# A change to a kernel

A Trainium2 kernel in Tile. Each change is traced through the code before it is run; then its result is given, and at the end why.

## The inputs

The reference program's inputs, by name, type and shape:

~~~text
L0_attn_x: float32 [8, 256, 128]
L0_attn_Wq: float32 [1024, 128]
L0_attn_Wk: float32 [1024, 128]
L0_attn_Wv: float32 [2048, 128]
L0_attn_Wb: float32 [16, 128]
L0_attn_Wa: float32 [16, 128]
L0_attn_A_log: float32 [16]
L0_attn_dt_bias: float32 [16]
L0_attn_Wo: float32 [128, 2048]
L0_attn_conv_q: float32 [1024, 4]
L0_attn_conv_k: float32 [1024, 4]
L0_attn_conv_v: float32 [2048, 4]
L0_ffn_weight: float32 [128, 128]
L1_attn_wq: float32 [128, 128]
L1_attn_wk: float32 [32, 128]
L1_attn_wv: float32 [32, 128]
L1_attn_wo: float32 [128, 128]
L1_ffn_Wr: float32 [8, 128]
L1_ffn_Wg: float32 [8, 512, 128]
L1_ffn_Wu: float32 [8, 512, 128]
L1_ffn_Wd: float32 [8, 128, 512]
~~~

## The kernel

This version passes the check below. Parts that the changes do not touch are left out, as marked.

~~~python
from contextlib import ExitStack
import numpy as np
import concourse.bass as bass
import concourse.tile as tile
from concourse import mybir
from concourse._compat import with_exitstack
F32 = mybir.dt.float32
I32 = mybir.dt.int32
AF = mybir.ActivationFunctionType
ALU = mybir.AluOpType
AX = mybir.AxisListType
PSUM = bass.MemoryType.PSUM
DRAM = bass.MemoryType.DRAM
P = 128
B, T, D = 8, 256, 128
NT = B * T // P
H, DK, DV, KW = 16, 64, 128, 4
C = 64
NC = T // C
NPR = H // 2
HP = NPR // 2
NH = NPR // HP
S32 = 32
# ... lines 24 to 33 stand in the diff
N_CONST = C_LE64 + 1
def constants():
    r = np.arange(P)
    row, col = r[:, None], r[None, :]
    same = row // C == col // C
    c = np.zeros((P, N_CONST, P), np.float32)
    c[:, C_ID] = row == col
    c[:, C_LE] = same & (row <= col)
    c[:, C_GT] = same & (row > col)
    c[:, C_ONE] = same
    c[:, C_CAUSAL + 1] = np.where(col <= row, 0.0, NEG)
    c[:, C_LE64, :C] = row % C <= col[:, :C]
    c[:, C_LE64, C : C + 2] = r[:, None] // C == np.arange(2)
    for h in range(2):
        for i in range(HP):
            c[S32 * i + h, C_LE64, C + S32 + HP * h + i] = 1.0
    eye = np.tile(np.eye(S32, dtype=np.float32).reshape(1, S32, S32), (P, 1, 1))
# ... lines 51 to 70 stand in the diff
    while parts:
        for part in list(parts):
            try:
                next(part)
            except StopIteration:
                parts.remove(part)
        yield
@with_exitstack
def block_kernel(ctx: ExitStack, tc: tile.TileContext, a, out):
    nc = tc.nc
    mm = nc.tensor.matmul
    cp = ctx.enter_context(tc.tile_pool(name="const", bufs=1))
    x_in = a["x"].rearrange("(n p) d -> p n d", p=P)
    x_out = out.rearrange("(n p) d -> p n d", p=P)
    dram = ctx.enter_context(tc.tile_pool(name="dram", bufs=1, space=DRAM))
    x1 = dram.tile([P, NT, D], F32, name="x1")
    xTd = dram.tile([P, NT * P], F32, name="xTd")
    cst = cp.tile([P, N_CONST, P], F32, name="cst")
    nc.scalar.dma_start(cst, a["cst"])
    wab = cp.tile([P, 2, 2 * NPR], F32, name="wab")
    nc.scalar.dma_start(wab, a["wab"].rearrange("d p g i -> d p (g i)"))
    gate = cp.tile([P, 2, NPR], F32, name="gate")
    for j, name in enumerate(("A_log", "dt_bias")):
        for par in range(2):
            nc.scalar.dma_start(gate[C * par : C * par + C, j, :], a[name][par].partition_broadcast(C))
    conv = cp.tile([P, 32, KW], F32, name="conv")
    nc.sync.dma_start(conv, a["conv"])
    def const(i):
        return cst[:, i, :]
    ident, le, gt, ones = const(C_ID), const(C_LE), const(C_GT), const(C_ONE)
    le64 = const(C_LE64)[:, :C]
    heads = const(C_LE64)[:, C : C + S32]
    pick = const(C_LE64)[:, C + S32 : C + S32 + 2 * HP].rearrange("p (h i) -> p h i", h=2)
    epsln = cp.tile([P, 1], F32, name="epsln")
    nc.gpsimd.memset(epsln, 1e-5)
    def over_heads(m):
# ... lines 107 to 131 stand in the diff
    shape = [P, NBC, NPR]
    la = wp.tile(shape, F32, name="la")
    beta = wp.tile(shape, F32, name="beta")
    pin = wp.tile(shape, F32, name="pin")
    dec = wp.tile(shape, F32, name="dec")
    pend = wp.tile(shape, F32, name="pend")
    wo = wp.tile([P, H, D], F32, name="wo")
    with tc.tile_pool(name="g_ln", bufs=2) as lp, tc.tile_pool(name="g_lp", bufs=4, space=PSUM) as pp:
        x = lp.tile([P, NT, D], F32, name="x", bufs=1)
        xT = lp.tile([P, NT * P], F32, name="xT", bufs=1)
        for q in range(4):
            nc.sync.dma_start(x[:, 4 * q : 4 * q + 4, :], x_in[:, 4 * q : 4 * q + 4, :])
# ... lines 144 to 150 stand in the diff
            for par in range(2):
                rows = slice(C * par, C * par + C)
                mm(ps[rows, t, :], xT[:, t * C : (t + 1) * C], wab[:, par, :], start=True, stop=True)
        z = lp.tile(shape, F32, tag="rla", name="gate_z")
        e = lp.tile(shape, F32, tag="dm", name="gate_e")
        u = lp.tile(shape, F32, tag="rla", name="gate_u")
        r = lp.tile(shape, F32, tag="dm", name="gate_r")
        negA = wp.tile([P, NPR], F32, name="negA")
        def over_chunks(v):
            return v.unsqueeze(1).to_broadcast(shape)
        nc.vector.tensor_tensor(z, ps[:, :, 0:NPR], over_chunks(gate[:, 1, :]), ALU.add)
        nc.scalar.activation(beta, ps[:, :, NPR : 2 * NPR], AF.Exp, scale=-1.0)
        nc.vector.tensor_scalar(beta, beta, 1.0, None, ALU.add)
        nc.vector.reciprocal(beta, beta)
        nc.vector.tensor_scalar(beta, beta, 2.0, None, ALU.mult)
        nc.vector.scalar_tensor_tensor(e, z, -1.0, z, ALU.mult, ALU.min)
        nc.scalar.activation(e, e, AF.Exp)
        nc.scalar.activation(negA, gate[:, 0, :], AF.Exp)
        nc.vector.tensor_scalar(negA, negA, -1.0, None, ALU.mult)
        nc.vector.tensor_scalar(u, e, 1.0, None, ALU.add)
        nc.vector.scalar_tensor_tensor(e, u, -1.0, e, ALU.add, ALU.subtract)
        nc.vector.reciprocal(r, u)
        nc.vector.tensor_tensor(e, e, r, ALU.mult)
        nc.scalar.activation(u, u, AF.Ln)
        nc.vector.tensor_tensor(u, u, e, ALU.subtract)
        nc.vector.scalar_tensor_tensor(u, z, 0.0, u, ALU.max, ALU.add)
        nc.vector.tensor_tensor(la, u, over_chunks(negA), ALU.mult)
        for lhsT, dst, name in ((le, pin, "pin"), (gt, dec, "dec"), (ones, pend, "pend")):
            ps = pp.tile(shape, F32, tag="ps", name=f"{name}ps")
            mm(ps, lhsT, la, start=True, stop=True)
            nc.scalar.activation(dst, ps, AF.Exp)
    with (
        gx,
        tc.tile_pool(name="g_s", bufs=2) as sp,
        tc.tile_pool(name="g_b", bufs=2) as bp,
        tc.tile_pool(name="g_g", bufs=2) as gp,
        tc.tile_pool(name="g_d", bufs=2, space=DRAM) as dp,
        tc.tile_pool(name="g_pa", bufs=2, space=PSUM) as pa,
        tc.tile_pool(name="g_pb", bufs=2, space=PSUM) as pb,
        tc.tile_pool(name="g_pc", bufs=1, space=PSUM) as pc,
        tc.tile_pool(name="g_pp", bufs=3, space=PSUM) as pp,
    ):
        mts = [wp.tile([P, NH, NC, HP, C], F32, name=f"mt{i}") for i in range(2)]
        for m in mts:
            nc.gpsimd.memset(m, 0.0)
        def projected(xT, step, i0, i1, dst, tag):
            w = sp.tile([P, 2, P], F32, tag="w", name=f"w{tag}", bufs=6)
            nc.sync.dma_start(w, a["wqkv"][step])
            ps = pa.tile([P, 2, T], F32, tag="pa", name=f"proj{tag}")
# ... lines 200 to 225 left out
        def rows(h):
            return slice(C * h, C * h + C)
        def quad(h, k):
            return slice(C * h + S32 * k, C * h + S32 * k + S32)
        def channels(b, kq):
            xT = bp.tile([P, T], F32, tag="xT", name=f"xT{b}")
            nc.sync.dma_start(xT, xTd[:, b * T : (b + 1) * T])
            nrm = bp.tile([P, 2, NC, NPR], F32, tag="nrm", name=f"nrm{b}")
            for n in range(NH):
                ps = pb.tile([P, 2 * T], F32, tag="ps", name=f"nr{b}_{n}")
                for i in range(HP):
                    dst = kq[n][:, i]
# ... lines 238 to 243 left out
                nps = pb.tile([P, 2, NC, HP], F32, tag="ps", name=f"nps{b}_{n}")
# ... lines 245 to 257 left out
        def values(b, xT, vt, rn):
            for i in range(NPR):
                vT = sp.tile([P, NC, 2, C], F32, tag="vT", name=f"vT{b}_{i}")
                dst = vT.rearrange("p c h t -> p h c t")
# ... lines 262 to 266 left out
        def chunks(b, kq, nrm, mt):
            bc = slice(b * NC, (b + 1) * NC)
            small = [P, NC, NPR]
            r2 = bp.tile(small, F32, tag="r2", name=f"r2{b}")
            rn = bp.tile(small, F32, tag="rn", name=f"rn{b}")
# ... lines 272 to 280 left out
            at = {}
            for c in range(NC):
                tag = f"{b}_{c}"
                cols = slice(c * C, (c + 1) * C)
# ... lines 285 to 291 left out
                ps = pb.tile([P, NPR, C], F32, tag="ps", name=f"G{tag}")
# ... lines 293 to 297 left out
                for n in range(NH):
                    ps = pb.tile([P, HP, 2, C], F32, tag="ps", name=f"kk{tag}_{n}")
# ... lines 300 to 310 left out
                    at[c, n] = bp.tile([P, HP, C], F32, tag="at", name=f"at{tag}_{n}", bufs=16)
                    nc.vector.tensor_tensor(at[c, n], ps[:, :, 1, :], dz[:, hs], ALU.mult)
                if c > 0:
                    ps = pb.tile([P, NPR, C], F32, tag="ps", name=f"pb{tag}")
# ... lines 315 to 321 left out
            ps = pc.tile([NC * NPR, P], F32, tag="ps", name=f"nbT{b}")
# ... lines 323 to 339 left out
            tmp = gp.tile([P, S32 * S32 // 4], F32, tag="tmp", name=f"tmp{b}", bufs=1)
            for s in range(S32 - 1):
                n, m = s + 1, S32 - 1 - s
                to = tmp[:, : n * m].rearrange("p (j t) -> p j t", t=m)
# ... lines 344 to 362 left out
            for n in range(NH):
                ps = pc.tile([P, NC, HP, S32], F32, tag="ps", name=f"X{b}_{n}")
# ... lines 365 to 374 left out
                xs = gp.tile([P, NC, HP, S32], F32, tag="xs", name=f"xs{b}_{n}")
# ... lines 376 to 380 left out
                ps = pc.tile([P, NC, HP, S32], F32, tag="ps", name=f"M{b}_{n}")
# ... lines 382 to 395 left out
        def recurrence(b, kq, vt, nrm, mt, at, nbp):
            S = [None] * NH
            ss = bp.tile([P, NC, NPR], F32, tag="ss", name=f"ss{b}")
            for c in range(NC):
                for n in range(NH):
                    tag = f"{b}_{c}_{n}"
                    hs = slice(n * HP, (n + 1) * HP)
                    cols = slice(c * C, (c + 1) * C)
# ... lines 404 to 410 left out
                    ps = pp.tile([P, HP, C], F32, tag="ps", name=f"kt{tag}")
# ... lines 412 to 422 left out
                        ps = pp.tile([P, HP, C], F32, tag="ps", name=f"Y{tag}")
# ... lines 424 to 428 left out
                    ps = pp.tile([P, HP, DV], F32, tag="ps", name=f"W{tag}")
# ... lines 430 to 434 left out
                        ps = pp.tile([P, HP, DV], F32, tag="ps", name=f"Sp{tag}")
# ... lines 436 to 452 left out
                    ps = pp.tile([P, HP, DV], F32, tag="ps", name=f"O{tag}")
# ... lines 454 to 457 left out
                    nc.vector.tensor_reduce(ss[:, c, hs], sq, AX.X, ALU.add)
            eps = bp.tile([P, NC, NPR], F32, tag="eps", name=f"eps{b}")
            nc.vector.tensor_scalar(eps, nrm[:, 1], 1e-6, None, ALU.mult)
            nc.vector.scalar_tensor_tensor(ss, ss, 1.0 / DV, eps, ALU.mult, ALU.add)
            rs = bp.tile([P, NC, NPR], F32, tag="rs", name=f"rs{b}")
            rsqrt(rs, ss, f"o{b}")
            xr = bp.tile([P, 2, D], F32, tag="xr", name=f"xr{b}")
            nc.sync.dma_start(xr, x_in[:, 2 * b : 2 * b + 2, :])
            for t in range(2):
                oT = {}
                yps = pp.tile([P, D], F32, tag="ps", name=f"yps{b}_{t}")
                for n in range(NH):
                    for par in range(2):
                        c = 2 * t + par
                        hs = slice(n * HP, (n + 1) * HP)
                        o = vt[n][:, c]
                        for i in range(HP):
                            h = n * HP + i
                            nc.scalar.activation(o[:, i], o[:, i], AF.Copy, scale=rs[:, c, h : h + 1])
                        ps = pp.tile([P, HP, P], F32, tag="ps", name=f"oTps{b}_{c}_{n}")
                        for i in range(HP):
                            nc.tensor.transpose(ps[:, i, :], o[:, i, :], ident)
                        oT[par, n] = gp.tile([P, HP, P], F32, tag="oT", name=f"oT{b}_{c}_{n}", bufs=3)
                        nc.vector.tensor_copy(oT[par, n], ps)
                    for h in range(2 * HP):
                        for par in range(2):
                            mm(
                                yps[rows(par), :],
                                oT[par, n][:, h // 2, rows(h % 2)],
                                wo[:, 2 * HP * n + h, :],
                                start=(n == 0 and h == 0),
                                stop=(n == NH - 1 and h == 2 * HP - 1),
                            )
                nc.vector.tensor_tensor(xr[:, t, :], yps, xr[:, t, :], ALU.add)
            nc.sync.dma_start(x1[:, 2 * b : 2 * b + 2, :], xr)
        before = None
        for b in range(B + 1):
            if b < B:
                kq = [bp.tile([P, HP, 2, T], F32, tag="kq", name=f"kq{b}_{n}", bufs=4) for n in range(NH)]
                xT, nrm = channels(b, kq)
                mt = mts[b % 2]
                parts = chunks(b, kq, nrm, mt)
            if before:
                recurrence(*before)
            if b < B:
                vt = [bp.tile([P, NC, HP, DV], F32, tag="vt", name=f"vt{b}_{n}", bufs=4) for n in range(NH)]
                values(b, xT, vt, parts[1])
                before = (b, kq, vt, nrm, mt, parts[0], parts[2])
    with (
# ... lines 507 to 517 stand in the diff
        nc.sync.dma_start(wq, a["wq1"])
        wk = wp.tile([P, P], F32, name="wk")
        nc.sync.dma_start(wk, a["wk1"])
        wv = wp.tile([P, NKV * HD], F32, name="wv")
        nc.sync.dma_start(wv, a["wv1"])
        wo1 = wp.tile([P, GS, D], F32, name="wo1")
        nc.sync.dma_start(wo1, a["wo1"])
        sel = wp.tile([P, NKV], F32, name="sel")
        nc.sync.dma_start(sel, a["sel"])
        wr = wp.tile([P, E], F32, name="wr")
        nc.sync.dma_start(wr, a["wr"])
        rank = wp.tile([P, E], F32, name="rank")
        nc.sync.dma_start(rank, a["rank"])
        lc = wp.tile([P, N_LISTS], F32, name="lc")
        nc.sync.dma_start(lc, a["lists"])
        wg = wp.tile([P, E * DFF], F32, name="wg")
        wu = wp.tile([P, E * DFF], F32, name="wu")
        wd = wp.tile([P, E * DFF], F32, name="wd")
        for q in range(4):
            cols = slice(q * E * DFF // 4, (q + 1) * E * DFF // 4)
            nc.sync.dma_start(wg[:, cols], a["wg"][:, cols])
            nc.sync.dma_start(wu[:, cols], a["wu"][:, cols])
            nc.sync.dma_start(wd[:, cols], a["wd"][:, cols])
        sgn = wp.tile([P, D], F32, name="sgn")
        neg = wp.tile([P, D], F32, name="neg")
        nc.vector.tensor_scalar(sgn, wf, 0.0, None, ALU.is_gt)
# ... lines 544 to 668 stand in the diff
                nc.vector.tensor_tensor(cand, cand, ranks, ALU.mult)
                nc.vector.tensor_reduce(top, cand, AX.X, ALU.max)
                nc.vector.tensor_tensor(dst, cand, over_cols(top, E), ALU.is_equal)
            first_max(sc, score[0], hit[:, 0])
            nc.vector.scalar_tensor_tensor(rest, hit[:, 0], -2.0, sc, ALU.mult, ALU.add)
            first_max(rest, score[1], hit[:, 1])
            nc.vector.tensor_tensor(den, score[0], score[1], ALU.add)
# ... lines 676 to 709 stand in the diff
            nc.vector.tensor_reduce(tiles, cut, AX.X, ALU.add)
            tri = tmp("tri", [2, E, E])
            nc.vector.tensor_tensor(
                tri,
                lc[:, L_TRI : L_TRI + 2 * E * E].rearrange("p (a e f) -> p a e f", a=2, e=E),
                tiles.unsqueeze(1).unsqueeze(1).to_broadcast([P, 2, E, E]),
                ALU.mult,
# ... lines 717 to 796 stand in the diff
                hT = sp.tile([P, NF, P], F32, tag="hT", name=f"hT{tag}", bufs=3)
                nc.scalar.copy(hT, ps)
                ps = pp.tile([P, D], F32, tag="ps", name=f"o{tag}")
                for f in range(NF):
# ... lines 801 to 836 stand in the diff
    i = {k: np.asarray(v) for k, v in inputs.items()}
    def t(m):
        return np.swapaxes(m, -1, -2)
    wq1 = np.zeros((D, GS, NKV, 32), np.float32)
    wq1[..., :HD] = t(i["L1_attn_wq"]).reshape(D, NKV, GS, HD).transpose(0, 2, 1, 3)
    wk1 = np.zeros((D, NKV, 32), np.float32)
    wk1[..., :HD] = t(i["L1_attn_wk"]).reshape(D, NKV, HD)
    wo1 = np.zeros((NKV, 32, GS, D), np.float32)
    wo1[:, :HD] = t(i["L1_attn_wo"]).reshape(NKV, GS, HD, D).transpose(0, 2, 1, 3)
    sel = np.zeros((NKV, 32, NKV), np.float32)
    for g in range(NKV):
        sel[g, HD, g] = 1.0
    cst, eye = constants()
    arrays = {
        "x": i["L0_attn_x"].reshape(B * T, D),
        "cst": cst,
        "eye": eye,
        "wab": np.stack([t(i["L0_attn_Wa"]), t(i["L0_attn_Wb"])]).reshape(2, D, NPR, 2).transpose(1, 3, 0, 2),
        "A_log": i["L0_attn_A_log"].reshape(NPR, 2).T,
        "dt_bias": i["L0_attn_dt_bias"].reshape(NPR, 2).T,
        "conv": np.concatenate([i["L0_attn_conv_q"], i["L0_attn_conv_k"], i["L0_attn_conv_v"]])
        .reshape(32, P, KW)
        .transpose(1, 0, 2),
        "wqkv": np.concatenate(
            [
                np.stack([t(i["L0_attn_Wk"]).reshape(D, NPR, P), t(i["L0_attn_Wq"]).reshape(D, NPR, P)], axis=2),
                t(i["L0_attn_Wv"]).reshape(D, NPR, 2, DV),
            ],
            axis=1,
        ).transpose(1, 0, 2, 3),
        "wo": t(i["L0_attn_Wo"]).reshape(H, DV, D).transpose(1, 0, 2),
        "wf": t(i["L0_ffn_weight"]),
        "wq1": wq1.reshape(D, GS, P),
        "wk1": wk1.reshape(D, P),
        "wv1": t(i["L1_attn_wv"]),
        "wo1": wo1.reshape(P, GS, D),
        "sel": sel.reshape(P, NKV),
        "lists": lists(),
        "wr": t(i["L1_ffn_Wr"]),
        "rank": np.tile(np.arange(E, 0, -1, dtype=np.float32), (P, 1)),
        "wg": t(i["L1_ffn_Wg"]).transpose(1, 0, 2).reshape(D, E * DFF),
        "wu": t(i["L1_ffn_Wu"]).transpose(1, 0, 2).reshape(D, E * DFF),
        "wd": t(i["L1_ffn_Wd"]).reshape(E, NF, P, D).transpose(2, 0, 1, 3).reshape(P, E * DFF),
    }
    arrays = {f"in_{k}": np.ascontiguousarray(v) for k, v in arrays.items()}
    nc = bacc.Bacc("TRN2", target_bir_lowering=False, num_devices=1)
    aps = {
        k[3:]: nc.dram_tensor(k, v.shape, mybir.dt.from_np(v.dtype), kind="ExternalInput").ap()
# ... lines 885 to 891 left out
~~~

## The check

Each version is built for the chip and then run in the instruction-level simulator with its race detector on. The run must end, and the outputs must be finite and agree with the reference within bounds. A version can fail by a data race, a semaphore race, a deadlock, NaN or inf, wrong values, a read of memory that it has not written, or a refusal by the build. The simulator fills memory that was never written with NaN and refuses most reads of bytes that still belong to an earlier tile. Tile gives a tile its slot at its first write; tiles of one tag take their slots in the order in which the code first writes them, while other ready work may be reordered; a deadlock over slots is found when the kernel is built.

## Change 1, to the kernel above

~~~diff
--- before.py
+++ after.py
@@ -24,10 +24,8 @@
 NKV, GS, HD = 4, 4, 8
 E, DFF = 8, 512
 NF = DFF // P
-TG = 4
-NSEG = 2
-NS = NT // NSEG
-KT = (2 * NS * P + E * (P - 1)) // P
+TS = T // P
+LISTS = (12, 4)
 NEG = -1e30
 C_ID, C_LE, C_GT, C_ONE, C_CAUSAL = 0, 1, 2, 3, 4
 C_LE64 = C_CAUSAL + 2
@@ -51,20 +49,19 @@
     return c, eye
 L_LT, L_ONE, L_IOTA = 0, P, 2 * P
 L_ID = L_IOTA + P
-L_TRI = L_ID + 2 * NS
+L_TRI = L_ID + NT
 L_CUT = L_TRI + 2 * E * E
-N_LISTS = L_CUT + E * NS
+N_LISTS = L_CUT + NT
 def lists():
     c = np.zeros((P, N_LISTS), np.float32)
     r = np.arange(P)
     c[:, L_LT : L_LT + P] = r[:, None] < r[None, :]
     c[:, L_ONE : L_ONE + P] = 1.0
     c[:, L_IOTA : L_IOTA + P] = r[None, :]
-    c[:, L_ID : L_ID + 2 * NS] = np.tile(P * np.arange(NS)[None, :] + r[:, None], (1, 2))
+    c[:, L_ID : L_ID + NT] = P * np.arange(NT)[None, :] + r[:, None]
     e = np.arange(E)
-    tri = np.stack([e[None, :] < e[:, None], e[None, :] <= e[:, None]])
-    c[:, L_TRI : L_TRI + 2 * E * E] = tri.reshape(-1)
-    c[:, L_CUT : L_CUT + E * NS] = np.tile(P * np.arange(NS), E)
+    c[:, L_TRI : L_TRI + 2 * E * E] = np.stack([e[None, :] < e[:, None], e[None, :] <= e[:, None]]).reshape(-1)
+    c[:, L_CUT : L_CUT + NT] = P * np.arange(NT)
     return c
 def in_turns(*parts):
     parts = list(parts)
@@ -107,25 +104,18 @@
         return m.unsqueeze(1).to_broadcast([P, 4, P])
     def over_cols(v, n=P):
         return v.unsqueeze(2).to_broadcast([P, v.shape[1], n])
-    def layernorm_T(t0, dst, sp, pp, tag):
-        st = sp.tile([P, TG, 6], F32, tag="ln_st", name=f"st{tag}")
-        mv = sp.tile([P, TG, 2], F32, tag="ln_mv", name=f"mv{tag}")
-        rstd = sp.tile([P, TG], F32, tag="ln_rstd", name=f"rstd{tag}")
-        xn = sp.tile([P, TG, D], F32, tag="ln_xn", name=f"xn{tag}")
-        for j in range(TG):
-            nc.vector.bn_stats(st[:, j, :], x[:, t0 + j, :])
+    def layernorm(x, xn, sp, tag):
+        n = x.shape[1]
+        st = sp.tile([P, n, 6], F32, tag="ln_st", name=f"st{tag}")
+        mv = sp.tile([P, n, 2], F32, tag="ln_mv", name=f"mv{tag}")
+        rstd = sp.tile([P, n], F32, tag="ln_rstd", name=f"rstd{tag}")
+        for j in range(n):
+            nc.vector.bn_stats(st[:, j, :], x[:, j, :])
             nc.vector.bn_aggr(mv[:, j, :], st[:, j, :])
         nc.scalar.activation(rstd, mv[:, :, 1], AF.Sqrt, bias=epsln)
         nc.vector.reciprocal(rstd, rstd)
-        for j in range(TG):
-            nc.vector.tensor_scalar(
-                xn[:, j, :], x[:, t0 + j, :], mv[:, j, 0:1], rstd[:, j : j + 1], ALU.subtract, ALU.mult
-            )
-        ps = pp.tile([P, TG, P], F32, tag="ps", name=f"lnps{tag}")
-        for j in range(TG):
-            nc.tensor.transpose(ps[:, j, :], xn[:, j, :], ident)
-        nc.scalar.copy(dst, ps.rearrange("p n t -> p (n t)"))
-        return xn
+        for j in range(n):
+            nc.vector.tensor_scalar(xn[:, j, :], x[:, j, :], mv[:, j, 0:1], rstd[:, j : j + 1], ALU.subtract, ALU.mult)
     gx = ExitStack()
     wp = gx.enter_context(tc.tile_pool(name="g_w", bufs=1))
     NBC = B * NC
@@ -144,7 +134,12 @@
         nc.sync.dma_start(wo, a["wo"])
         for q in range(4):
             cols = slice(512 * q, 512 * (q + 1))
-            layernorm_T(4 * q, xT[:, cols], lp, pp, f"a{q}")
+            xn = lp.tile([P, 4, D], F32, tag="ln_xn", name=f"xna{q}")
+            layernorm(x[:, 4 * q : 4 * q + 4, :], xn, lp, f"a{q}")
+            ps = pp.tile([P, 4, P], F32, tag="ps", name=f"lnpsa{q}")
+            for j in range(4):
+                nc.tensor.transpose(ps[:, j, :], xn[:, j, :], ident)
+            nc.scalar.copy(xT[:, cols], ps.rearrange("p n t -> p (n t)"))
             nc.sync.dma_start(xTd[:, cols], xT[:, cols])
         ps = pp.tile([P, NBC, 2 * NPR], F32, tag="ps", name="gateps")
         for t in range(NBC):
@@ -507,11 +502,11 @@
         tc.tile_pool(name="t_w", bufs=1) as wp,
         tc.tile_pool(name="t_s", bufs=2) as sp,
         tc.tile_pool(name="t_pp", bufs=4, space=PSUM) as pp,
-        tc.tile_pool(name="t_p4", bufs=4, space=PSUM) as p4,
+        tc.tile_pool(name="t_p2", bufs=2, space=PSUM) as p2,
     ):
-        x = wp.tile([P, NT, D], F32, name="x")
-        for q in range(4):
-            nc.sync.dma_start(x[:, 4 * q : 4 * q + 4, :], x1[:, 4 * q : 4 * q + 4, :])
+        xb = [wp.tile([P, TS, D], F32, name=f"x{b}") for b in range(B)]
+        for b in range(B):
+            nc.sync.dma_start(xb[b], x1[:, TS * b : TS * b + TS, :])
         wf = wp.tile([P, D], F32, name="wf")
         nc.sync.dma_start(wf, a["wf"])
         wq = wp.tile([P, GS, P], F32, name="wq")
@@ -544,125 +539,150 @@
         nc.vector.tensor_scalar(neg, wf, 0.0, None, ALU.is_lt)
         nc.vector.tensor_tensor(sgn, sgn, neg, ALU.subtract)
         causal = cst[:, C_CAUSAL : C_CAUSAL + 2, :].rearrange("p c t -> p (c t)")
-        def add_projection(q, lhsT, rhs, name):
-            ps = pp.tile([P, TG, D], F32, tag="ps", name=f"{name}{q}")
-            for j in range(TG):
-                mm(ps[:, j, :], lhsT[:, j * P : (j + 1) * P], rhs, start=True, stop=True)
-            nc.vector.tensor_tensor(x[:, 4 * q : 4 * q + 4, :], ps, x[:, 4 * q : 4 * q + 4, :], ALU.add)
-        def sign_layer(q):
-            xT = sp.tile([P, TG * P], F32, tag="xT", name=f"xTf{q}")
-            layernorm_T(4 * q, xT, sp, pp, f"f{q}")
-            add_projection(q, xT, sgn, "sl")
-        def attention(q):
-            sign_layer(q)
+        def normed(x, tag):
+            xn = sp.tile([P, TS, D], F32, tag="xn", name=f"xn{tag}", bufs=3)
+            layernorm(x, xn, sp, tag)
+            ps = pp.tile([P, TS, P], F32, tag="ps", name=f"lnps{tag}")
+            for j in range(TS):
+                nc.tensor.transpose(ps[:, j, :], xn[:, j, :], ident)
+            xT = sp.tile([P, T], F32, tag="xT", name=f"xT{tag}", bufs=3)
+            nc.scalar.copy(xT, ps.rearrange("p n t -> p (n t)"))
+            return xn, xT
+        def scores(b, j, m0, nk, qT, kT):
+            hb = GS // nk
+            pss = [p2.tile([P, 2, hb, nk * P], F32, tag="p2", name=f"sc{b}_{j}_{m0}_{i}") for i in range(NKV // 2)]
+            for m in range(hb):
+                for g in range(NKV):
+                    rows = slice(32 * g, 32 * g + HD)
+                    mm(
+                        pss[g // 2][:, g % 2, m],
+                        qT[rows, m0 + m, j * P : (j + 1) * P],
+                        kT[rows, : nk * P],
+                        start=True,
+                        stop=True,
+                    )
+            return pss
+        def softmax(b, j, m0, nk, pss, va, av):
+            hb = GS // nk
+            mask = causal[:, (2 - nk) * P :]
+            low = sp.tile([P, NKV, hb], F32, tag="low", name=f"low{b}_{j}_{m0}")
+            aT = []
+            for g in range(NKV):
+                tag = f"{b}_{j}_{m0}_{g}"
+                sc = sp.tile([P, hb, nk * P], F32, tag="scs", name=f"scs{tag}", bufs=6)
+                for m in range(hb):
+                    lo = low[:, g, m : m + 1]
+                    nc.vector.tensor_tensor_reduce(
+                        sc[:, m], pss[g // 2][:, g % 2, m], mask, -(HD**-0.5), -NEG, ALU.add, ALU.min, lo
+                    )
+                    nc.scalar.activation(sc[:, m], sc[:, m], AF.Exp, bias=lo, scale=-1.0)
+                tp = pp.tile([P, nk, hb, P], F32, tag="ps", name=f"tp{tag}")
+                for k in range(nk):
+                    for m in range(hb):
+                        nc.tensor.transpose(tp[:, k, m, :], sc[:, m, k * P : (k + 1) * P], ident)
+                aT.append(sp.tile([P, nk, hb, P], F32, tag="aT", name=f"aT{tag}", bufs=8))
+                if g % 2:
+                    nc.vector.tensor_copy(aT[g], tp)
+                else:
+                    nc.scalar.copy(aT[g], tp)
+            for k in range(nk):
+                for g in range(NKV):
+                    mm(
+                        av[32 * g : 32 * g + 32, m0 : m0 + hb, :],
+                        va[:, k, g, :],
+                        aT[g][:, k],
+                        start=(k == 0),
+                        stop=(k == nk - 1),
+                    )
+        def finish(b, j, av, ys):
+            cx = sp.tile([P, GS, P], F32, tag="cx", name=f"cx{b}_{j}")
+            nc.scalar.copy(cx, av)
+            dn = pp.tile([P, GS, NKV], F32, tag="ps", name=f"dn{b}_{j}")
+            for m in range(GS):
+                mm(dn[:, m, :], cx[:, m, :], sel, start=True, stop=True)
+            rn = sp.tile([P, GS, NKV], F32, tag="rn", name=f"rn{b}_{j}")
+            nc.vector.reciprocal(rn, dn)
+            rd = sp.tile([P, GS, NKV, 32], F32, tag="rd", name=f"rd{b}_{j}")
+            nc.gpsimd.tensor_copy(rd, rn.unsqueeze(3).to_broadcast([P, GS, NKV, 32]))
+            db = pp.tile([P, GS, P], F32, tag="ps", name=f"db{b}_{j}")
+            for m in range(GS):
+                mm(db[:, m, :], rd[:, m].rearrange("p g r -> p (g r)"), ident, start=True, stop=True)
+            nc.vector.tensor_tensor(cx, db, cx, ALU.mult)
+            for m in range(GS):
+                mm(ys[:, j, :], cx[:, m, :], wo1[:, m, :], start=(m == 0), stop=(m == GS - 1))
+        def attention(b):
+            x = xb[b]
+            _, xT = normed(x, f"f{b}")
+            ps = pp.tile([P, TS, D], F32, tag="ps", name=f"sl{b}")
+            for j in range(TS):
+                mm(ps[:, j, :], xT[:, j * P : (j + 1) * P], sgn, start=True, stop=True)
+            nc.vector.tensor_tensor(x, ps, x, ALU.add)
             yield
-            xT = sp.tile([P, TG * P], F32, tag="xT", name=f"xTa{q}")
-            layernorm_T(4 * q, xT, sp, pp, f"t{q}")
-            qT = sp.tile([P, GS, TG * P], F32, tag="qT", name=f"qT{q}")
-            kT = sp.tile([P, TG * P], F32, tag="kT", name=f"kT{q}")
-            for m in range(GS):
-                ps = pp.tile([P, TG * P], F32, tag="ps", name=f"q1_{q}_{m}")
-                mm(ps, wq[:, m, :], xT, start=True, stop=True)
-                nc.scalar.copy(qT[:, m, :], ps)
-            ps = pp.tile([P, TG * P], F32, tag="ps", name=f"k1_{q}")
+            _, xT = normed(x, f"t{b}")
+            qT = sp.tile([P, GS, T], F32, tag="qT", name=f"qT{b}")
+            kT = sp.tile([P, T], F32, tag="kT", name=f"kT{b}")
+            for i in range(GS // 2):
+                ps = pp.tile([P, 2, T], F32, tag="ps", name=f"q1_{b}_{i}")
+                for m in range(2):
+                    mm(ps[:, m, :], wq[:, 2 * i + m, :], xT, start=True, stop=True)
+                nc.scalar.copy(qT[:, 2 * i : 2 * i + 2, :], ps)
+            ps = pp.tile([P, T], F32, tag="ps", name=f"k1_{b}")
             mm(ps, wk, xT, start=True, stop=True)
-            nc.scalar.copy(kT, ps)
-            va = sp.tile([P, TG, NKV, 32], F32, tag="va", name=f"va{q}")
+            nc.vector.tensor_copy(kT, ps)
+            va = sp.tile([P, TS, NKV, 32], F32, tag="va", name=f"va{b}")
             nc.gpsimd.memset(va, 0.0)
             nc.gpsimd.memset(va[:, :, :, HD : HD + 1], 1.0)
-            ps = pp.tile([P, TG, NKV, HD], F32, tag="ps", name=f"v1_{q}")
-            for j in range(TG):
+            ps = pp.tile([P, TS, NKV, HD], F32, tag="ps", name=f"v1_{b}")
+            for j in range(TS):
                 mm(ps[:, j], xT[:, j * P : (j + 1) * P], wv, start=True, stop=True)
             nc.vector.tensor_copy(va[:, :, :, 0:HD], ps)
-            ys = pp.tile([P, TG, D], F32, tag="ps", name=f"ao{q}")
-            for j in range(TG):
-                nk = j % 2 + 1
-                k0 = (j - j % 2) * P
-                hb = GS // nk
-                mask = causal[:, (2 - nk) * P :]
-                aT = [sp.tile([P, 2, GS, P], F32, tag=f"aT{g}", name=f"aT{q}_{j}_{g}") for g in range(NKV)]
-                low = sp.tile([P, NKV, GS], F32, tag="low", name=f"low{q}_{j}")
-                for m0 in range(0, GS, hb):
-                    pss = [p4.tile([P, hb, nk * P], F32, tag="sc", name=f"sc{q}_{j}_{m0}_{g}") for g in range(NKV)]
-                    for m in range(hb):
-                        for g in range(NKV):
-                            rows = slice(32 * g, 32 * g + HD)
-                            mm(
-                                pss[g][:, m],
-                                qT[rows, m0 + m, j * P : (j + 1) * P],
-                                kT[rows, k0 : k0 + nk * P],
-                                start=True,
-                                stop=True,
-                            )
-                    for g in range(NKV):
-                        tag = f"{q}_{j}_{m0}_{g}"
-                        sc = sp.tile([P, hb, nk * P], F32, tag="scs", name=f"scs{tag}", bufs=4)
-                        for m in range(hb):
-                            lo = low[:, g, m0 + m : m0 + m + 1]
-                            nc.vector.tensor_tensor_reduce(
-                                sc[:, m], pss[g][:, m], mask, -(HD**-0.5), -NEG, ALU.add, ALU.min, lo
-                            )
-                            nc.scalar.activation(sc[:, m], sc[:, m], AF.Exp, bias=lo, scale=-1.0)
-                        tp = pp.tile([P, nk, hb, P], F32, tag="ps", name=f"tp{tag}")
-                        for k in range(nk):
-                            for m in range(hb):
-                                nc.tensor.transpose(tp[:, k, m, :], sc[:, m, k * P : (k + 1) * P], ident)
-                        to = aT[g][:, :nk, m0 : m0 + hb]
-                        if g % 2:
-                            nc.vector.tensor_copy(to, tp)
-                        else:
-                            nc.scalar.copy(to, tp)
-                    yield
-                av = pp.tile([P, GS, P], F32, tag="ps", name=f"av{q}_{j}")
-                for k in range(nk):
-                    for g in range(NKV):
-                        mm(
-                            av[32 * g : 32 * g + 32],
-                            va[:, j - j % 2 + k, g, :],
-                            aT[g][:, k],
-                            start=(k == 0),
-                            stop=(k == nk - 1),
-                        )
-                cx = sp.tile([P, GS, P], F32, tag="cx", name=f"cx{q}_{j}")
-                nc.scalar.copy(cx, av)
-                dn = pp.tile([P, GS, NKV], F32, tag="ps", name=f"dn{q}_{j}")
-                for m in range(GS):
-                    mm(dn[:, m, :], cx[:, m, :], sel, start=True, stop=True)
-                rd = sp.tile([P, GS, NKV, 32], F32, tag="rd", name=f"rd{q}_{j}")
-                nc.vector.reciprocal(rd[:, :, :, 0], dn)
-                nc.gpsimd.tensor_copy(
-                    rd[:, :, :, 1:], rd[:, :, :, 0:1].to_broadcast([P, GS, NKV, 31])
-                )
-                db = pp.tile([P, GS, P], F32, tag="ps", name=f"db{q}_{j}")
-                for m in range(GS):
-                    mm(db[:, m, :], rd[:, m].rearrange("p g r -> p (g r)"), ident, start=True, stop=True)
-                nc.vector.tensor_tensor(cx, db, cx, ALU.mult)
-                for m in range(GS):
-                    mm(ys[:, j, :], cx[:, m, :], wo1[:, m, :], start=(m == 0), stop=(m == GS - 1))
+            ys = pp.tile([P, TS, D], F32, tag="ps", name=f"ao{b}")
+            parts = [(j, m0, j + 1) for j in range(TS) for m0 in range(0, GS, GS // (j + 1))]
+            pss = scores(b, *parts[0], qT, kT)
+            yield
+            for i, (j, m0, nk) in enumerate(parts):
+                ahead = scores(b, *parts[i + 1], qT, kT) if i + 1 < len(parts) else None
+                if m0 == 0:
+                    av = pp.tile([P, GS, P], F32, tag="ps", name=f"av{b}_{j}")
+                softmax(b, j, m0, nk, pss, va, av)
+                if m0 + GS // nk == GS:
+                    finish(b, j, av, ys)
+                pss = ahead
                 yield
-            nc.vector.tensor_tensor(x[:, 4 * q : 4 * q + 4, :], ys, x[:, 4 * q : 4 * q + 4, :], ALU.add)
-        def route(q, seg, i0):
-            n = slice(i0, i0 + TG)
-            xT = sp.tile([P, TG * P], F32, tag="xT", name=f"xTe{q}")
-            xn = layernorm_T(4 * q, xT, sp, pp, f"e{q}")
-            nc.sync.dma_start(seg["xn"].rearrange("(n p) d -> p n d", p=P)[:, n, :], xn)
-            ps = pp.tile([P, TG, E], F32, tag="ps", name=f"lg{q}")
-            for j in range(TG):
+            nc.vector.tensor_tensor(x, ys, x, ALU.add)
+        class Tokens:
+            def __init__(self, t0, n):
+                self.t0, self.n, self.s = t0, n, t0
+                self.kt = (2 * n * P + E * (P - 1)) // P
+                self.xn = dram.tile([n * P, D], F32, name=f"xn{t0}")
+                self.ys = dram.tile([self.kt * P, D], F32, name=f"ys{t0}")
+                self.lg = wp.tile([P, n, E], F32, name=f"lg{t0}")
+        def route(b, seg):
+            xn, xT = normed(xb[b], f"e{b}")
+            n = slice(TS * b - seg.t0, TS * b - seg.t0 + TS)
+            nc.sync.dma_start(seg.xn.rearrange("(n p) d -> p n d", p=P)[:, n, :], xn)
+            ps = pp.tile([P, TS, E], F32, tag="ps", name=f"lg{b}")
+            for j in range(TS):
                 mm(ps[:, j], xT[:, j * P : (j + 1) * P], wr, start=True, stop=True)
+            nc.vector.tensor_copy(seg.lg[:, n, :], ps)
+        def choose(seg):
+            s, n = seg.s, seg.n
             def small(name):
-                return sp.tile([P, TG, E], F32, tag=name, name=f"{name}{q}")
+                return wp.tile([P, n, E], F32, name=f"{name}{s}")
             def one(name):
-                return sp.tile([P, TG], F32, tag=name, name=f"{name}{q}")
-            sc, rest, cand = small("r_sc"), small("r_rest"), small("r_cand")
+                return wp.tile([P, n], F32, name=f"{name}{s}")
+            lg, sc, rest, cand = seg.lg, small("r_sc"), small("r_rest"), small("r_cand")
             mx, den, top = one("r_mx"), one("r_den"), one("r_top")
-            nc.vector.tensor_reduce(mx, ps, AX.X, ALU.max)
-            nc.vector.tensor_tensor(sc, ps, over_cols(mx, E), ALU.subtract)
+            nc.vector.tensor_reduce(mx, lg, AX.X, ALU.max)
+            nc.vector.tensor_tensor(sc, lg, over_cols(mx, E), ALU.subtract)
             nc.scalar.activation(sc, sc, AF.Exp)
             nc.vector.tensor_reduce(den, sc, AX.X, ALU.add)
             nc.vector.reciprocal(den, den)
             nc.vector.tensor_tensor(sc, sc, over_cols(den, E), ALU.mult)
-            ranks = rank.unsqueeze(1).to_broadcast([P, TG, E])
-            score, hit = [one("r_s0"), one("r_s1")], seg["hit"][:, :, n, :]
+            ranks = rank.unsqueeze(1).to_broadcast([P, n, E])
+            score = [one("r_s0"), one("r_s1")]
+            hit = seg.hit = wp.tile([P, 2, n, E], F32, name=f"hit{s}")
+            seg.w = wp.tile([P, 2, n], F32, name=f"cw{s}")
             def first_max(src, best, dst):
                 nc.vector.tensor_reduce(best, src, AX.X, ALU.max)
                 nc.vector.tensor_tensor(cand, src, over_cols(best, E), ALU.is_equal)
@@ -676,34 +696,28 @@
             nc.vector.tensor_scalar(den, den, float(np.finfo(np.float32).eps), None, ALU.add)
             nc.vector.reciprocal(den, den)
             for i in range(2):
-                nc.vector.tensor_tensor(seg["w"][:, i, n], score[i], den, ALU.mult)
-        def segment(s):
-            return {
-                "xn": dram.tile([NS * P, D], F32, name=f"xn{s}"),
-                "ys": dram.tile([KT * P, D], F32, name=f"ys{s}"),
-                "hit": sp.tile([P, 2, NS, E], F32, tag="hit", name=f"hit{s}"),
-                "w": sp.tile([P, 2, NS], F32, tag="cw", name=f"cw{s}"),
-            }
-        def make_lists(s, seg):
+                nc.vector.tensor_tensor(seg.w[:, i], score[i], den, ALU.mult)
+        def make_lists(seg):
+            s, n, kt, hit = seg.s, seg.n, seg.kt, seg.hit
             def tmp(name, shape, dtype=F32):
-                return sp.tile([P] + shape, dtype, tag=f"l_{name}", name=f"l_{name}{s}", bufs=1)
-            hit = seg["hit"]
-            both = tmp("both", [NS, E])
+                return wp.tile([P] + shape, dtype, name=f"l_{name}{s}")
+            both = tmp("both", [n, E])
             nc.vector.tensor_tensor(both, hit[:, 0], hit[:, 1], ALU.add)
-            ahead = tmp("ahead", [NS + 1, E])
-            nc.gpsimd.memset(ahead[:, 0, :], 0.0)
-            for n in range(NS):
-                nc.vector.tensor_tensor(ahead[:, n + 1, :], ahead[:, n, :], both[:, n, :], ALU.add)
-            ps = pp.tile([P, NS + 1, E], F32, tag="ps", name=f"place{s}")
+            upto = tmp("upto", [n, E])
+            nc.vector.tensor_copy(upto[:, 0], both[:, 0])
+            for i in range(1, n):
+                nc.vector.tensor_tensor(upto[:, i, :], upto[:, i - 1, :], both[:, i, :], ALU.add)
             lt, one, iota = (lc[:, i : i + P] for i in (L_LT, L_ONE, L_IOTA))
-            mm(ps[:, NS, :], one, ahead[:, NS, :], start=True, stop=True)
-            mm(ps[:, :NS, :], one, ahead[:, :NS, :], start=True, stop=False)
-            mm(ps[:, :NS, :], lt, both, start=False, stop=True)
-            cut = tmp("cut", [E, NS])
+            ps = pp.tile([P, n + 1, E], F32, tag="ps", name=f"place{s}")
+            mm(ps[:, n, :], one, upto[:, n - 1, :], start=True, stop=True)
+            mm(ps[:, 0, :], lt, both[:, 0, :], start=True, stop=True)
+            mm(ps[:, 1:n, :], one, upto[:, : n - 1, :], start=True, stop=False)
+            mm(ps[:, 1:n, :], lt, both[:, 1:, :], start=False, stop=True)
+            cut = tmp("cut", [E, n])
             nc.vector.tensor_tensor(
                 cut,
-                ps[:, NS, :].unsqueeze(2).to_broadcast([P, E, NS]),
-                lc[:, L_CUT : L_CUT + E * NS].rearrange("p (e j) -> p e j", j=NS),
+                ps[:, n, :].unsqueeze(2).to_broadcast([P, E, n]),
+                lc[:, L_CUT : L_CUT + n].unsqueeze(1).to_broadcast([P, E, n]),
                 ALU.is_gt,
             )
             tiles = tmp("tiles", [E])
@@ -717,80 +731,82 @@
             )
             first = tmp("first", [2, E])
             nc.vector.tensor_reduce(first, tri, AX.X, ALU.add)
-            past = tmp("past", [KT, E])
+            nc.vector.tensor_scalar(first[:, 0, :], first[:, 0, :], float(P), None, ALU.mult)
+            place = tmp("place", [n, E])
+            nc.vector.tensor_tensor(place, ps[:, :n, :], first[:, 0, :].unsqueeze(1).to_broadcast([P, n, E]), ALU.add)
+            at2 = tmp("at2", [2, n, E])
+            nc.vector.tensor_tensor(at2, hit, place.unsqueeze(1).to_broadcast([P, 2, n, E]), ALU.mult)
+            pl = tmp("pl", [2 * n])
+            nc.vector.tensor_reduce(pl, at2.rearrange("p c n e -> p (c n) e"), AX.X, ALU.add)
+            seg.at = tmp("at", [2 * n], I32)
+            nc.vector.tensor_copy(seg.at, pl)
+            ti = tmp("ti", [2 * n], I32)
+            nc.vector.tensor_scalar(ti, seg.at, 7, None, ALU.logical_shift_right)
+            tf = tmp("tf", [2 * n])
+            nc.vector.tensor_copy(tf, ti)
+            row = tmp("row", [2 * n])
+            nc.vector.scalar_tensor_tensor(row, tf, -float(P), pl, ALU.mult, ALU.add)
+            inrow = tmp("inrow", [2 * n, P])
+            nc.vector.tensor_tensor(inrow, over_cols(row), iota.unsqueeze(1).to_broadcast([P, 2 * n, P]), ALU.is_equal)
+            intile = tmp("intile", [2, n, kt])
+            flat = intile.rearrange("p c n k -> p (c n) k")
+            nc.vector.tensor_tensor(
+                flat, over_cols(tf, kt), iota[:, :kt].unsqueeze(1).to_broadcast([P, 2 * n, kt]), ALU.is_equal
+            )
+            ids = lc[:, L_ID : L_ID + n].unsqueeze(1).unsqueeze(3).to_broadcast([P, 2, n, kt])
+            nc.vector.tensor_tensor(intile, intile, ids, ALU.mult)
+            ps = pp.tile([P, kt], F32, tag="ps", name=f"token{s}")
+            for c in range(2 * n):
+                mm(ps, inrow[:, c, :], flat[:, c, :], start=(c == 0), stop=(c == 2 * n - 1))
+            seg.tok = tmp("tok", [kt], I32)
+            nc.vector.tensor_copy(seg.tok, ps)
+            past = tmp("past", [kt, E])
             nc.vector.tensor_tensor(
                 past,
-                first[:, 1, :].unsqueeze(1).to_broadcast([P, KT, E]),
-                iota[:, :KT].unsqueeze(2).to_broadcast([P, KT, E]),
+                first[:, 1, :].unsqueeze(1).to_broadcast([P, kt, E]),
+                iota[:, :kt].unsqueeze(2).to_broadcast([P, kt, E]),
                 ALU.is_le,
             )
-            ex = tmp("ex", [KT])
+            ex = tmp("ex", [kt])
             nc.vector.tensor_reduce(ex, past, AX.X, ALU.add)
             nc.vector.tensor_scalar(ex, ex, float(E - 1), None, ALU.min)
-            seg["ex"] = sp.tile([P, KT], I32, tag="ex", name=f"ex{s}")
-            nc.vector.tensor_copy(seg["ex"], ex)
-            nc.vector.tensor_scalar(first[:, 0, :], first[:, 0, :], float(P), None, ALU.mult)
-            place = tmp("place", [NS, E])
-            nc.vector.tensor_tensor(
-                place, ps[:, :NS, :], first[:, 0, :].unsqueeze(1).to_broadcast([P, NS, E]), ALU.add
-            )
-            at2 = tmp("at2", [2, NS, E])
-            nc.vector.tensor_tensor(at2, hit, place.unsqueeze(1).to_broadcast([P, 2, NS, E]), ALU.mult)
-            pl = tmp("pl", [2 * NS])
-            nc.vector.tensor_reduce(pl, at2.rearrange("p c n e -> p (c n) e"), AX.X, ALU.add)
-            seg["at"] = sp.tile([P, 2 * NS], I32, tag="at", name=f"at{s}")
-            nc.vector.tensor_copy(seg["at"], pl)
-            ti = tmp("ti", [2 * NS], I32)
-            nc.vector.tensor_scalar(ti, seg["at"], 7, None, ALU.logical_shift_right)
-            tf = tmp("tf", [2 * NS])
-            nc.vector.tensor_copy(tf, ti)
-            row = tmp("row", [2 * NS])
-            nc.vector.scalar_tensor_tensor(row, tf, -float(P), pl, ALU.mult, ALU.add)
-            inrow = tmp("inrow", [2 * NS, P])
-            nc.vector.tensor_tensor(
-                inrow, over_cols(row), iota.unsqueeze(1).to_broadcast([P, 2 * NS, P]), ALU.is_equal
-            )
-            intile = tmp("intile", [2 * NS, KT])
-            nc.vector.tensor_tensor(
-                intile, over_cols(tf, KT), iota[:, :KT].unsqueeze(1).to_broadcast([P, 2 * NS, KT]), ALU.is_equal
-            )
-            nc.vector.tensor_tensor(intile, intile, over_cols(lc[:, L_ID : L_ID + 2 * NS], KT), ALU.mult)
-            ps = pp.tile([P, KT], F32, tag="ps", name=f"token{s}")
-            for c in range(2 * NS):
-                mm(ps, inrow[:, c, :], intile[:, c, :], start=(c == 0), stop=(c == 2 * NS - 1))
-            seg["tok"] = sp.tile([P, KT], I32, tag="tok", name=f"tok{s}")
-            nc.vector.tensor_copy(seg["tok"], ps)
-        def experts(s, seg):
-            make_lists(s, seg)
-            yield
-            for k in range(KT):
+            seg.ex = tmp("exi", [kt], I32)
+            nc.vector.tensor_copy(seg.ex, ex)
+        def experts(seg):
+            s = seg.s
+            def rows(k):
                 tag = f"{s}_{k}"
-                xs = sp.tile([P, D], F32, tag="xs", name=f"xs{tag}", bufs=6)
+                xs = sp.tile([P, D], F32, tag="xs", name=f"xs{tag}", bufs=8)
                 nc.gpsimd.indirect_dma_start(
                     out=xs,
                     out_offset=None,
-                    in_=seg["xn"],
-                    in_offset=bass.IndirectOffsetOnAxis(ap=seg["tok"][:, k : k + 1], axis=0),
+                    in_=seg.xn,
+                    in_offset=bass.IndirectOffsetOnAxis(ap=seg.tok[:, k : k + 1], axis=0),
                 )
                 ps = pp.tile([P, P], F32, tag="ps", name=f"xsT{tag}")
                 nc.tensor.transpose(ps, xs, ident)
                 xsT = sp.tile([P, P], F32, tag="xsT", name=f"xsT{tag}", bufs=3)
                 nc.scalar.copy(xsT, ps)
                 ev = nc.values_load(
-                    seg["ex"][0:1, k : k + 1],
+                    seg.ex[0:1, k : k + 1],
                     engines=[mybir.EngineType.PE],
                     min_val=0,
                     max_val=E - 1,
                     skip_runtime_bounds_check_because="at most E - 1 by the minimum that was taken",
                 )
-                gps = p4.tile([P, DFF], F32, tag="sc", name=f"g{tag}")
-                mm(gps, xsT, wg[:, bass.ds(ev * DFF, DFF)], start=True, stop=True)
-                ups = p4.tile([P, DFF], F32, tag="sc", name=f"u{tag}")
-                mm(ups, xsT, wu[:, bass.ds(ev * DFF, DFF)], start=True, stop=True)
+                return k, ev, xsT
+            def hidden(k, ev, xsT):
+                tag = f"{s}_{k}"
+                ps = p2.tile([P, 2, DFF], F32, tag="p2", name=f"gu{tag}")
+                for i, w in enumerate((wg, wu)):
+                    mm(ps[:, i], xsT, w[:, bass.ds(ev * DFF, DFF)], start=True, stop=True)
                 h = sp.tile([P, NF, P], F32, tag="h", name=f"h{tag}", bufs=3)
                 hf = h.rearrange("p f t -> p (f t)")
-                nc.scalar.activation(hf, gps, AF.Relu)
-                nc.vector.tensor_tensor(hf, ups, hf, ALU.mult)
+                nc.scalar.activation(hf, ps[:, 0], AF.Relu)
+                nc.vector.tensor_tensor(hf, ps[:, 1], hf, ALU.mult)
+                return k, ev, h
+            def output(k, ev, h):
+                tag = f"{s}_{k}"
                 ps = pp.tile([P, NF, P], F32, tag="ps", name=f"hTp{tag}")
                 for f in range(NF):
                     nc.tensor.transpose(ps[:, f, :], h[:, f, :], ident)
@@ -801,36 +817,53 @@
                     mm(ps, hT[:, f, :], wd[:, bass.ds(ev * DFF + f * D, D)], start=(f == 0), stop=(f == NF - 1))
                 y = sp.tile([P, D], F32, tag="y", name=f"y{tag}", bufs=4)
                 nc.vector.tensor_copy(y, ps)
-                nc.sync.dma_start(seg["ys"][k * P : (k + 1) * P, :], y)
+                nc.sync.dma_start(seg.ys[k * P : (k + 1) * P, :], y)
+            stage = {}
+            for i in range(seg.kt + 2):
+                if i < seg.kt:
+                    stage[i] = rows(i)
+                if 0 <= i - 1 < seg.kt:
+                    stage[i - 1] = hidden(*stage[i - 1])
+                if 0 <= i - 2:
+                    output(*stage.pop(i - 2))
                 yield
-            for n in range(NS):
-                xt = x[:, s * NS + n, :]
-                for i in range(2):
-                    y = sp.tile([P, D], F32, tag="yg", name=f"yg{s}_{n}_{i}", bufs=8)
+        def combine(seg):
+            for i in range(seg.n):
+                b, j = divmod(seg.t0 + i, TS)
+                for c in range(2):
+                    y = sp.tile([P, D], F32, tag="yg", name=f"yg{b}_{j}_{c}", bufs=8)
                     nc.gpsimd.indirect_dma_start(
                         out=y,
                         out_offset=None,
-                        in_=seg["ys"],
-                        in_offset=bass.IndirectOffsetOnAxis(ap=seg["at"][:, i * NS + n : i * NS + n + 1], axis=0),
+                        in_=seg.ys,
+                        in_offset=bass.IndirectOffsetOnAxis(ap=seg.at[:, c * seg.n + i : c * seg.n + i + 1], axis=0),
                     )
-                    nc.vector.scalar_tensor_tensor(xt, y, seg["w"][:, i, n : n + 1], xt, ALU.mult, ALU.add)
-                if n % 2:
-                    n0 = s * NS + n - 1
-                    nc.sync.dma_start(x_out[:, n0 : n0 + 2, :], x[:, n0 : n0 + 2, :])
+                    xt = xb[b][:, j, :]
+                    nc.vector.scalar_tensor_tensor(xt, y, seg.w[:, c, i : i + 1], xt, ALU.mult, ALU.add)
+                nc.sync.dma_start(x_out[:, seg.t0 + i, :], xb[b][:, j, :])
                 yield
-        def attended(s, seg):
-            for i in range(NS // TG):
-                q = s * (NS // TG) + i
-                yield from attention(q)
-                route(q, seg, i * TG)
-        before = iter(())
-        for s in range(NSEG):
-            seg = segment(s)
-            for _ in in_turns(before, attended(s, seg)):
+        def attended(bs, seg):
+            for i in range(0, len(bs), 2):
+                yield from in_turns(*(attention(b) for b in bs[i : i + 2]))
+                for b in bs[i : i + 2]:
+                    route(b, seg)
+                yield
+        work, late, t0 = iter(()), [], 0
+        for n in LISTS:
+            seg = Tokens(t0, n)
+            for _ in attended(range(t0 // TS, (t0 + n) // TS), seg):
+                for _ in range(2):
+                    next(work, None)
+            choose(seg)
+            make_lists(seg)
+            for _ in work:
                 pass
-            before = experts(s, seg)
-        for _ in before:
-            pass
+            work = in_turns(experts(seg), *late)
+            late = [combine(seg)]
+            t0 += n
+        for part in (work, *late):
+            for _ in part:
+                pass
 def kernel(**inputs):
     import concourse.bacc as bacc
     from concourse.bass_utils import run_bass_kernel_spmd
~~~

### Trace

1. The diff, hunk by hunk.
 - Constants: `TG`, `NSEG`, `NS`, `KT` go; `TS = T // P` = 2 and `LISTS = (12, 4)` come.
 - `lists()`: `L_ID` is NT = 16 wide, `L_CUT` 16 wide.
 - `layernorm_T` becomes `layernorm(x, xn, sp, tag)`, without transposes.
 - First phase: the transposes are inlined, with tags `ln_xn` and `ps`.
 - Tail pools: `t_p4` (4 bufs) becomes `t_p2` (2 bufs); `x` becomes eight `xb` tiles.
 - Attention: split into `normed`, `scores`, `softmax`, `finish`, one batch each; tags `xn`, `xT`, `p2`, `scs`, `aT`, `ps`, `low`, `cx`, `rn`, `rd`.
 - Routing: `Tokens`, `route`, `choose` over a whole list; tiles in `wp`.
 - `make_lists`: shapes by `n` and `kt`; `ahead` becomes `upto`.
 - Experts: three stages `rows`, `hidden`, `output`; `gu` in tag `p2`; `combine` is separate.
 - Driver: `attended` runs two batches in turns; `work` and `late` interleave.

2. Constants. `kt` for n = 12 is (3072 + 1016) // 128 = 31; for n = 4 it is (1024 + 1016) // 128 = 15. Lists of 12 and 4 token tiles are batches 0..5 and 6..7. `range(t0 // TS, (t0 + n) // TS)` gives range(0, 6) and range(6, 8). `N_LISTS` = 128·3 + 16 + 128 + 16 = 544 columns, and `lc` is shaped by it. This closes.

3. First phase. `layernorm(x[:, 4*q : 4*q+4, :], xn, lp, ...)` writes all four rows of `xn` before `nc.tensor.transpose(ps[:, j, :], xn[:, j, :], ident)` reads them. `ps` is [P, 4, 128] F32, 2 KiB, one bank. It closes.

4. PSUM space in the tail. `t_pp` has one tag, `ps`, in 4 slots; its widest tiles are `tp`, `av`, `db`, `q1` and `hTp` at 512 F32 = one bank. `t_p2` holds [P, 2, hb, nk*P] with hb·nk = 4, so 4 KiB, two banks, in 2 slots. The sum is 4 + 4 = 8 banks, exactly the eight banks the Trainium skill's PSUM page gives per partition. Each matmul output stays in one bank: `pss[g // 2][:, g % 2, m]` lies inside half `g % 2`, and `ps[:, i]` of `gu` is one bank. No refusal here.

5. SBUF. The largest single items are three weight tiles at 16 KiB, `aT` at 8 × 2 KiB = 16 KiB (formerly four tags × 2 × 4 KiB = 32 KiB), `scs` at 12 KiB and `inrow` at 24 · 128 · 4 = 12 KiB. Growth of the list tiles is offset by `aT`; nothing nears 208 KiB.

6. Slots of `p2`. `scores` takes both slots at once. The loop issues `ahead = scores(b, *parts[i + 1], qT, kT)` before `softmax(... pss ...)` reads the current pair. Can this block? The next pair waits for the current pair's release, which waits on `tensor_tensor_reduce(sc[:, m], pss[g // 2]...)`. Those reads need `scs` slots and no new `p2` slot. Other ready work may be scheduled past the waiting matmuls, so the softmax goes on and the slots come free. With two batches the order is b.0, b+1.0, b.1, b+1.1, each pair released by its own softmax. By itself this tag closes.

7. Slots of `ps` in `t_pp`, 4 in number. Which tiles live across a yield? `ys` is first written in `finish` for j = 0 (`mm(ys[:, j, :], cx[:, m, :], wo1...)`) and last read by `nc.vector.tensor_tensor(x, ys, x, ALU.add)` after the loop. `av` for j = 1 is created at `m0 == 0`, written there, and last read by `nc.scalar.copy(cx, av)` in `finish`, which runs only when `m0 + GS // nk == GS`.

8. The trips. `parts` is (0, 0, 1), (1, 0, 2), (1, 2, 2), because `range(0, 4, 4)` gives one m0 and `range(0, 4, 2)` gives 0 and 2.
 - i = 0: four `tp`, `av` for j = 0, `dn`, `db`, `ys`. `finish` runs in the same trip, so only `ys` is left.
 - i = 1: four `tp`, then `av` for j = 1, m0 = 0. 0 + 2 is not 4, so there is no `finish`; the trip yields with `ys` and `av` live.
 - i = 2: four `tp`, then the second half of `av`, then `finish`.

9. Two batches in turns. `attended` runs `in_turns(*(attention(b) for b in bs[i : i + 2]))`, and `in_turns` calls `next(part)` on each part per round. Both generators have the same yields, so they go in lock step. For batches 0 and 1 the order of first writes in tag `ps` is:
 - round of i = 0: ..., `ys` of 0, then four `tp`, `av`, `dn`, `db`, `ys` of 1. Held afterwards: `ys`0, `ys`1, two slots free.
 - round of i = 1: batch 0 passes its `tp` tiles through the free slots and writes `av`0 (three held); batch 1 passes four `tp` through the one remaining slot and writes `av`1. Held: `ys`0, `ys`1, `av`0, `av`1, all four slots.
 - round of i = 2: batch 0 needs a slot for `tp0_1_2_0`.

10. Can any of the four be released first? `av`0 waits for `copy(cx, av)`, a reader behind the second-half matmuls `av[32*g : 32*g + 32, m0 : m0 + hb, :]`, which need `aT` copied from that very `tp`. `ys`0 waits for the final add, behind `finish` of j = 1, behind the same `tp`. `av`1 and `ys`1 wait on batch 1's trip i = 2, whose `tp` tiles come later in the same tag. So the cycle is shut.

11. Could a reordering escape it? Tiles of one tag are first written in code order, so `tp0_1_2_0` cannot go ahead of `av`1, nor can `av`1 be deferred. Could batch 1's single free slot fail earlier? Its four `tp` of i = 1 each are released by a copy into `aT` (8 slots), so they pass one at a time; the stop is at `tp0_1_2_0`. In the first list `work` is `iter(())`, so no expert work matters.

12. The passing code: one `attention` per time, `av` first written after all its `tp` tiles and released before the next, `ys` alone across yields. One or two long-lived tiles in 4 slots; the count does not conflict.

13. The rest, briefly. `mm(ps[:, 0, :], lt, both[:, 0, :], start=True, stop=True)` finishes before the group on `1:n` opens, so the cleared bits harm nothing. In `softmax`, m0 = 2 with `start` clears bits of quadrants whose m0 = 0 columns are already complete. `nc.gpsimd.tensor_copy(rd, rn...)` reads and writes SBUF only. `flat` is a view of `intile`, scaled by `ids` before the `token` matmuls read it. `rows` writes `xsT` with 3 bufs, and `hidden` reads it one round later. No refusal was found ahead of scheduling.

14. Weighing. The only fault found is the exhaustion of tag `ps`: two `ys` and two half-filled `av` fill all four slots while the tiles that would finish them wait for a slot. It holds on every schedule that keeps a tag's first-write order, at the first pair of batches, and such a cycle is met when the kernel is built. The forecast is a deadlock over slots.

Verdict before the run: it deadlocks (chance of passing: 4 in 100).

### Result

The version deadlocked.

~~~text
DeadlockException: Deadlock detected!
Tile va2_12950 (needed by I-12951, InstMemset from kernel.py::633) is waiting for a slot of tag 'va' of pool 't_s' (bufs=2); all of that tag's slots are held by va0_12256, va1_12312.
Tile scs1_1_2_2_12779 (needed by I-12780, InstCustomDveAnt from kernel.py::575) is waiting for a slot of tag 'scs' of pool 't_s' (bufs=6); all of that tag's slots are held by scs0_1_2_0_12677, scs0_1_2_1_12689, scs0_1_2_2_12701, scs0_1_2_3_12713, scs1_1_2_0_12755, scs1_1_2_1_12767.
Tile tp0_1_2_0_12682 (needed by I-12683, InstMatmult from kernel.py::582) is waiting for a slot of tag 'ps' of pool 't_pp' (bufs=4); all of that tag's slots are held by ao0_12263, ao1_12319, av0_1_12550, av1_1_12618.
If the tiles on a line above must be live at the same time, raise bufs= for their tag or give some of them another tag.
  line 921, in kernel: with tile.TileContext(nc) as tc:
~~~

## Trying a fix

Steps 8 to 10 found it. In the `ps` line, `ao0` and `ao1` are their two `ys`, and `av0_1` and `av1_1` their half-filled `av`; `tp0_1_2_0` waits behind these four. The `scs` and `va` lines follow from it. A repair must stop `ys` living across yields.

~~~diff
--- before.py
+++ after.py
@@ -595,5 +595,5 @@
                         stop=(k == nk - 1),
                     )
-        def finish(b, j, av, ys):
+        def finish(b, j, av):
             cx = sp.tile([P, GS, P], F32, tag="cx", name=f"cx{b}_{j}")
             nc.scalar.copy(cx, av)
@@ -609,6 +609,8 @@
                 mm(db[:, m, :], rd[:, m].rearrange("p g r -> p (g r)"), ident, start=True, stop=True)
             nc.vector.tensor_tensor(cx, db, cx, ALU.mult)
+            ys = pp.tile([P, D], F32, tag="ps", name=f"ao{b}_{j}")
             for m in range(GS):
-                mm(ys[:, j, :], cx[:, m, :], wo1[:, m, :], start=(m == 0), stop=(m == GS - 1))
+                mm(ys, cx[:, m, :], wo1[:, m, :], start=(m == 0), stop=(m == GS - 1))
+            nc.vector.tensor_tensor(xb[b][:, j, :], ys, xb[b][:, j, :], ALU.add)
         def attention(b):
             x = xb[b]
@@ -637,5 +639,4 @@
                 mm(ps[:, j], xT[:, j * P : (j + 1) * P], wv, start=True, stop=True)
             nc.vector.tensor_copy(va[:, :, :, 0:HD], ps)
-            ys = pp.tile([P, TS, D], F32, tag="ps", name=f"ao{b}")
             parts = [(j, m0, j + 1) for j in range(TS) for m0 in range(0, GS, GS // (j + 1))]
             pss = scores(b, *parts[0], qT, kT)
@@ -647,8 +648,7 @@
                 softmax(b, j, m0, nk, pss, va, av)
                 if m0 + GS // nk == GS:
-                    finish(b, j, av, ys)
+                    finish(b, j, av)
                 pss = ahead
                 yield
-            nc.vector.tensor_tensor(x, ys, x, ALU.add)
         class Tokens:
             def __init__(self, t0, n):
~~~

Each `ys` is now written, added and released inside `finish`, so only `av0_1` and `av1_1` outlive a round and two of the four `ps` slots stay free. PSUM remains at eight banks. The add touches only row `j` of `xb[b]`, after `normed` has read it. The risk is a hidden second cycle when `gu` shares `p2` with `scores`: six `scs` slots just suffice to release the first tile of the second pair. Values in the new lists are the other risk. Chance of passing: 77 in 100.

The patched version passed the check.

The pass confirms that with two `av` held the remaining slots of `ps` carry the rest, and that the risks named for `p2` and values did not occur under the check; the patched version was not run on a chip. The patch cures the fault. It gives up the single add per batch for one per `j`. "A repair must stop `ys` living across yields" is too strong: an `av` local to `softmax`, copied out to SBUF there, should also free two slots. That is inferred and was not run.

## Why change 1 failed

The rule that decides the case is given with the check: tiles of one tag are first written in code order, so `av1_1`, which the code writes earlier, cannot be held back to leave a slot for `tp0_1_2_0`, on whose copy the releases depend.

Before the change two things protected these lines: a single `attention` ran at a time, and `av` was first written after all the `tp` tiles of its `j`, so no `av` crossed a `yield`.

On a chip. The build stops while the instructions are being ordered, so no program exists and nothing reaches a chip.

The trace in hindsight. The forecast was right. Steps 7 to 10 decided it by following `ys` and the half-filled `av` through two batches in turns, and step 11 placed the stop at the tile that the message names. Step 5 closed "nothing nears 208 KiB" without a total, a guess; the patched version leaves the SBUF tiles as they were and builds, so the space suffices. The message lists no `p2` tile, which agrees with step 6, and the patched version's pass bears it out. The trace did not foresee the `scs` and `va` waits, which are consequences.

To carry over. When a change runs two generators in turns over one pool tag, count the tiles each keeps live across a `yield`, times the number of generators, and check that a slot remains for the next tile that their release depends on.
